# A change to a kernel

A Trainium2 kernel in raw Bass. Each change is traced through the code before it is run; then its result is given, and at the end why.

## The inputs

The reference program's inputs, by name, type and shape:

~~~text
x: float32 [4, 1024, 256]
ctx_1024: float32 [4, 77, 256]
mask_BxS2_bk0: bool [4, 77]
L0_attn_wq: float32 [1024, 256]
L0_attn_wk: float32 [1024, 256]
L0_attn_wv: float32 [1024, 256]
L0_attn_wo: float32 [256, 1024]
L0_xattn_Wq: float32 [256, 256]
L0_xattn_bq: float32 [256]
L0_xattn_Wkv: float32 [256, 512]
L0_xattn_bkv: float32 [512]
L0_xattn_Wo: float32 [256, 256]
L0_xattn_bo: float32 [256]
L0_ffn_w_red: float32 [256, 16]
L0_ffn_wg: float32 [8, 16]
L0_ffn_W1: float32 [8, 256, 512]
L0_ffn_b1: float32 [8, 512]
L0_ffn_W2: float32 [8, 512, 256]
L0_ffn_b2: float32 [8, 256]
L1_attn_W_qkv: float32 [256, 192]
L1_attn_b_qkv: float32 [192]
L1_attn_W_out: float32 [64, 256]
L1_attn_b_out: float32 [256]
L1_xattn_in_proj_weight: float32 [256, 768]
L1_xattn_in_proj_bias: float32 [768]
L1_xattn_out_proj_weight: float32 [256, 256]
L1_xattn_out_proj_bias: float32 [256]
L1_ffn_w_r: float32 [256, 1]
L1_ffn_b_r: float32 [1]
L1_ffn_W1: float32 [256, 1024]
L1_ffn_b1: float32 [1024]
L1_ffn_W2: float32 [1024, 256]
L1_ffn_b2: float32 [256]
~~~

## The kernel

This version passes the check below. Parts that the changes do not touch are left out, as marked.

~~~python
from contextlib import ExitStack
import concourse.bass as bass
from concourse import mybir
F32 = mybir.dt.float32
F32R = mybir.dt.float32r
BF16 = mybir.dt.bfloat16
I32 = mybir.dt.int32
ALU = mybir.AluOpType
ACT = mybir.ActivationFunctionType
AX = mybir.AxisListType
P = 128
D = 256
EPS = 1e-5
class Tally:
    def __init__(self, sems):
        self.sems = sems
# ... lines 17 to 20 left out
    def inc(self, name, n=1):
        self.count[name] = self.count.get(name, 0) + n
    def at(self, name, back=0):
        value = self.count.get(name, 0) - back
        if self.reg is not None and self.per.get(name, 0):
            assert value > 0 or self.mute, name
            return self.reg * self.per[name] + value
        return value
    def loop(self, eng, trips, body):
        start = dict(self.count)
        self.mute = True
        body(0)
        self.mute = False
        per = {k: v - start.get(k, 0) for k, v in self.count.items()}
        self.count = dict(start)
        with eng.Fori(0, trips) as reg:
            self.per, self.reg = per, reg
            body(reg)
        self.per = self.reg = None
        self.count = {k: start.get(k, 0) + trips * n for k, n in per.items()}
class Writer(Tally):
    def __init__(self, nc, eng, role, sems, weights=0):
        super().__init__(sems)
        self.nc, self.eng, self.role = nc, eng, role
        self.weights = weights
    def on(self, role):
        return self.role == role and not self.mute
    def wait(self, name, value):
        if isinstance(value, int) and value <= 0:
            return
        self.eng.wait_ge(self.sems[name], value)
# ... lines 52 to 59 left out
    def link(self, ins, name):
        if ins is not None:
            ins.then_inc(self.sems[name], 1)
        self.inc(name)
        if ins is not None:
            self.wait(name, self.at(name))
# ... lines 66 to 68 left out
        self.sems = []
# ... lines 70 to 78 left out
        self.sems.append(self.nc.alloc_semaphore(name=f"{self.tag}_{name}"))
        return self.sems[-1]
class Choice(Room):
    def __init__(self, nc, ctx, X, B, w_r, b_r, W1, b1, W2, b2):
        super().__init__(nc, ctx, "h")
        NT = X.shape[1]
        self.X, self.B, self.TB = X, B, NT // B
        self.S = S = self.TB * P
# ... lines 87 to 91 left out
        self.place = self.sb("place", [P, TB], I32)
# ... lines 93 to 106 left out
        self.before = self.sb("before", [P, TB + 1])
# ... lines 108 to 112 left out
        self.at = self.sb("at", [P, NT], I32)
# ... lines 114 to 120 left out
    def constants(self, eng):
# ... lines 122 to 124 left out
        eng.iota(self.place[:, :], [[P, self.TB]], base=0, channel_multiplier=1).then_inc(self.s["cst"], 1)
        eng.wait_ge(self.s["cst"], 4)
        eng.affine_select(out=self.trib[:, :], in_=self.trib[:, :], compare_op=ALU.is_ge, fill=0.0, base=-1,
                          pattern=[[1, P]], channel_multiplier=-1).then_inc(self.s["cst"], 1)
        eng.tensor_copy(self.li[:, :], self.place[:, :]).then_inc(self.s["cst"], 1)
# ... lines 130 to 136 left out
    def weigh(self, w, b, k):
# ... lines 138 to 140 left out
        if w.on("vector"):
# ... lines 142 to 144 left out
            w.eng.tensor_tensor(self.prod[:, :, :], self.X[:, t:t + 2, :], self.wrow[:, :].unsqueeze(1).to_broadcast([P, 2, D]),
                                ALU.mult).then_inc(self.s["pr"], 1)
            w.eng.wait_ge(self.s["pr"], n + 1)
# ... lines 148 to 192 left out
    def places(self, w, b):
        TB, k = self.TB, 5 * b
        cols = slice(b * TB, (b + 1) * TB)
        if w.on("vector"):
            w.eng.scalar_tensor_tensor(out=self.u[:, :], in0=self.li[:, :], scalar=self.before[:, TB:TB + 1],
                                       in1=self.before[:, 0:TB], op0=ALU.add, op1=ALU.subtract).then_inc(self.s["pd"], 1)
            w.eng.wait_ge(self.s["pd"], k + 1)
            w.eng.tensor_tensor(self.d0[:, :], self.before[:, 0:TB], self.u[:, :], ALU.subtract).then_inc(self.s["pd"], 1)
# ... lines 201 to 205 left out
            w.eng.tensor_copy(self.at[:, cols], self.dest[:, :]).then_inc(self.s["at"], 1)
# ... lines 207 to 227 left out
def layer0_self_attention(nc, x, wqT, wkT, wvT, woT, y):
    TOK = x.shape[0]
    HD = 64
    SEG = wqT.shape[1] // HD
    ROWS = SEG * HD
    GH = 4
    GT = GH * HD
    NG = TOK // GT
    KC = ROWS // P
    SCALE = HD ** -0.5
    RING = 4
    XB = 3
    with ExitStack() as ctx:
# ... lines 241 to 243 left out
        wvh, wvl = (m.sb(n, [P, 2, SEG * HD], F32R) for n in ("wvh", "wvl"))
        wo = m.sb("wo", [P, KC, D])
# ... lines 246 to 251 left out
        qhi, qlo, khi, klo = (m.sb(n, [P, 2, GH, 512], F32R) for n in ("qhi", "qlo", "khi", "klo"))
# ... lines 253 to 257 left out
        vd = m.sb("vd", [P, 2, KC, HD])
        pr = m.sb("pr", [P, RING, ROWS])
        total = m.sb("total", [P, 2, ROWS])
        nmax = m.sb("nmax", [P, 2, KC])
        nT = m.sb("nT", [KC, 2, P])
        rowmask = m.sb("rowmask", [KC, KC, P], mybir.dt.bfloat16)
# ... lines 264 to 267 left out
        oT = m.sb("oT", [P, 2, KC, P])
        res = m.sb("res", [P, 2, D])
        bst = m.sb("bst", [P, 2, 6])
        mv = m.sb("mv", [P, 2, 2])
# ... lines 272 to 275 left out
        idle = m.sb("idle", [1, 1])
        psS = m.ps("psS", [P, 2, 2, 512])
        psX = m.ps("psX", [P, 2, 512])
        psO = m.ps("psO", [P, 512])
        psM = m.ps("psM", [P, 512])
        names = ("cst", "cstv", "wq", "wk", "wv", "w", "x", "mi", "md", "ma", "xl", "wh", "wl", "mn", "ch", "a0", "a1", "b0", "b1", "bv", "mx", "mxr", "mt", "mb", "s", "e",
                 "ad", "pv", "nm", "rec", "ot", "var", "pl", "rstd", "y", "yo", "dv")
        sems = {n: m.sem(n) for n in names}
# ... lines 284 to 296 stand in the diff
            if w.on("sync"):
                row, slot = w.fixed(g % NG * GT), w.fixed(g % XB)
                w.waits(("var", w.at("var")), ("mi", w.at("mi")))
                w.eng.dma_start(xg[:, bass.ds(slot, 1), :, :],
                                x[bass.ds(row, GT), :].rearrange("(t p) c -> p t c", p=P)).then_inc(sems["x"], 16)
                w.eng.dma_start(xs[:, :, :], x[bass.ds(row, GT), :].rearrange("(t p) c -> p t c", p=P))\
                    .then_inc(sems["x"], 16)
            w.inc("x", 32)
# ... lines 305 to 309 left out
        def misc(w, what, G, buf, more=True, bank=None, back=(0, 0), fresh=False):
            kind = what[0]
            ps = psM if bank is None else bank
            if w.on("tensor"):
                w.wait("md", w.at("md", back[0]))
                w.wait("ma", w.at("ma", back[1]))
                if kind == "T":
# ... lines 317 to 321 left out
                elif kind in "QK":
# ... lines 323 to 329 left out
                elif kind == "V":
                    _, tt, c2 = what
                    w.wait("wl", 1)
                    w.wait("xl", w.at("xl"))
                    for n, (xp, wp) in enumerate(((xh, wvh), (xh, wvl), (xl, wvh))):
# ... lines 335 to 337 left out
                elif kind == "S":
                    w.wait("ad", w.at("ad", 3 if more else 0))
                    for q in range(2):
                        last = w.eng.matmul(ps[q * HD:(q + 1) * HD, :], ones[:, :], total[:, buf, q * 512:(q + 1) * 512],
                                            start=True, stop=True)
                elif kind == "O":
                    w.wait("w", 16)
                    w.wait("ot", w.at("ot"))
                    for c in range(KC):
                        last = w.eng.matmul(ps[:, 0:D], oT[:, buf, c, :], wo[:, c, :], start=c == 0, stop=c == KC - 1)
                last.then_inc(sems["mi"], 1)
            w.inc("mi")
            if kind == "T":
                if w.on("scalar"):
                    w.wait("mi", w.at("mi"))
                    w.wait("xl", w.at("xl"))
                    w.eng.activation(xT[:, :, :].rearrange("p a b -> p (a b)"), ps[:, :], ACT.Copy).then_inc(sems["ma"], 1)
                    w.eng.activation(xh[:, :, :].rearrange("p a b -> p (a b)"), ps[:, :], ACT.Copy).then_inc(sems["ma"], 1)
                if w.on("vector"):
                    w.wait("ma", w.at("ma", -2))
                    w.eng.tensor_tensor(xl[:, :, :].rearrange("p a b -> p (a b)"), xT[:, :, :].rearrange("p a b -> p (a b)"),
                                        xh[:, :, :].rearrange("p a b -> p (a b)").bitcast(F32), ALU.subtract).then_inc(sems["xl"], 1)
                w.inc("xl")
                w.inc("ma")
            elif kind in "QK":
# ... lines 363 to 365 left out
                def dst(t):
                    v = t[:, bass.ds(buf, 1), :, c * HD:(c + 1) * HD]
                    return v.rearrange("p b h t -> p (b h) t")
                if w.on("scalar"):
                    if what == ("Q", 0) and not fresh:
                        taken(w)
                    w.wait("mi", w.at("mi"))
                    w.eng.activation(dst(hi), src, ACT.Copy).then_inc(sems["ch"], 1)
                w.inc("ch")
                if w.on("vector"):
                    if what == ("Q", 0) and not fresh:
                        taken(w)
                    w.wait("ch", w.at("ch"))
                    w.eng.tensor_tensor(dst(lo), src, dst(hi).bitcast(F32), ALU.subtract).then_inc(sems["md"], 1)
            elif kind == "V":
                _, tt, c2 = what
                if w.on("scalar"):
                    w.wait("bv", w.at("bv"))
                    w.wait("mi", w.at("mi"))
                    w.eng.activation(vg[:, tt, c2 * 512:(c2 + 1) * 512], ps[:, :], ACT.Copy).then_inc(sems["ma"], 1)
            elif kind == "S":
                if w.on("vector"):
                    w.wait("mi", w.at("mi"))
                    w.eng.transpose(turned[:, :], ps[:, :]).then_inc(sems["md"], 1)
            elif kind == "O":
                if w.on("vector"):
                    w.wait("mi", w.at("mi"))
# ... lines 393 to 407 stand in the diff
                w.wait("var", w.at("var"))
                w.link(w.eng.tensor_tensor(rstd[:, buf, 0:1], mv[:, buf, 1:2], eps[:, :], ALU.add), "pl")
                w.link(w.eng.tensor_tensor(rstd[:, buf, 1:2], rstd[:, buf, 0:1], mhalf[:, :], ALU.pow), "pl")
                w.link(w.eng.tensor_tensor(rstd[:, buf, 2:3], mv[:, buf, 0:1], rstd[:, buf, 1:2], ALU.mult), "pl")
                w.eng.tensor_tensor(rstd[:, buf, 3:4], zero[:, :], rstd[:, buf, 2:3], ALU.subtract).then_inc(sems["rstd"], 1)
            else:
                w.inc("pl", 3)
            w.inc("rstd")
        def norm_out(w, G, buf):
            if w.on("scalar"):
                w.wait("rstd", w.at("rstd"))
                w.eng.activation(res[:, buf, :], res[:, buf, :], ACT.Identity, bias=rstd[:, buf, 3:4],
                                 scale=rstd[:, buf, 1:2]).then_inc(sems["y"], 1)
            w.inc("y")
            if w.on("sync"):
                row = w.fixed(G * GT + buf * P)
                w.waits(("y", w.at("y")))
                w.eng.dma_start(y[bass.ds(row, P), :], res[:, buf, :]).then_inc(sems["yo"], 16)
            w.inc("yo", 16)
        def build(w, gbuf, j, b):
            if w.on("sync"):
                gbuf = w.fixed(gbuf)
                w.waits(("md", w.at("md")), ("s", w.at("s")))
# ... lines 431 to 435 left out
            w.inc(f"a{b}", 8 * 16)
            w.inc(f"b{b}", 4 * 16)
        def build_v(w, j, b):
            if w.on("sync"):
                w.waits(("ma", w.at("ma")), ("pv", w.at("pv", 1)))
                tt, half = j // 2, j % 2
                for c2 in range(2):
                    w.eng.dma_start(vd[c2 * HD:(c2 + 1) * HD, b, :, :],
# ... lines 444 to 458 stand in the diff
            w.inc("mx")
            if w.on("vector"):
                w.wait("mx", w.at("mx"))
                w.eng.tensor_reduce(nmax[:, half, u:u + 1], psX[:, half, :], AX.X, ALU.max, negate=True)\
                    .then_inc(sems["mxr"], 1)
            w.inc("mxr")
        def max_rows(w, b):
            if w.on("tensor"):
                w.wait("mxr", w.at("mxr"))
                for half in range(2):
                    last = w.eng.transpose(psX[0:KC, 0, half * P:(half + 1) * P], nmax[:, half, :], ident[:, :])
                last.then_inc(sems["mt"], 1)
            w.inc("mt")
            if w.on("vector"):
# ... lines 473 to 485 stand in the diff
            if w.on("tensor"):
                if a == 0:
                    if kc == 0:
                        w.wait(f"b{b}", w.at(f"b{b}"))
                    w.wait("e", w.at("e", 1))
                elif kc == 0:
                    w.wait("mb", w.at("mb"))
                kt, qt = (kB, qB) if a else (kA, qA)
                for q in range(2):
                    last = w.eng.matmul(psS[:, half, q, :], kt[:, b, kc * P:(kc + 1) * P], qt[:, b, q * 512:(q + 1) * 512],
# ... lines 496 to 501 left out
            n = w.count.get("e", 0) % RING
            if w.on("scalar"):
                w.wait("s", w.at("s"))
                w.wait("pv", w.at("pv", {0: 3, 1: 2}.get(kc, 1 - kc % 2)))
                w.wait("ad", w.at("ad", 3 if kc in (0, 5, 6, 7) else 2))
                w.eng.activation(pr[:, n, :], psS[:, half, :, :].rearrange("p a b -> p (a b)"), ACT.Exp, scale=SCALE)\
                    .then_inc(sems["e"], 1)
            w.inc("e")
        def add_up(w, kc, buf):
            if kc == 0:
                return
            n = (w.count["e"] - 1) % RING
            if w.on("gpsimd"):
                w.wait("e", w.at("e"))
                if kc == 1:
# ... lines 517 to 519 left out
                first = pr[:, (n - 1) % RING, :] if kc == 1 else total[:, buf, :]
                w.eng.tensor_tensor(total[:, buf, :], first, pr[:, n, :], ALU.add).then_inc(sems["ad"], 1)
            w.inc("ad")
        def values(w, kc, b):
            n = w.count.get("pv", 0) % RING
            if w.on("tensor"):
                if kc == 0:
# ... lines 527 to 529 left out
                for q in range(2):
                    last = w.eng.matmul(psO[q * HD:(q + 1) * HD, :], vd[:, b, kc, :], pr[:, n, q * 512:(q + 1) * 512],
                                        start=kc == 0, stop=kc == KC - 1)
                last.then_inc(sems["pv"], 1)
            w.inc("pv")
        def take_out(w):
            if w.on("scalar"):
                w.wait("pv", w.at("pv"))
                w.wait("ot", w.at("ot"))
                w.eng.activation(oU[:, :], psO[:, :], ACT.Copy).then_inc(sems["nm"], 1)
            w.inc("nm")
        def turn_back(w):
            if w.on("vector"):
                w.wait("md", w.at("md"))
                w.wait("ot", w.at("ot"))
                w.link(w.eng.reciprocal(inv[:, :], turned[:, 0:512:32]), "dv")
                w.eng.transpose(rec[:, :], inv[:, :].unsqueeze(2).to_broadcast([P, 16, 32])).then_inc(sems["rec"], 1)
            else:
                w.inc("dv")
            w.inc("rec")
        def divide(w, j):
            if w.on("gpsimd"):
                w.wait("nm", w.at("nm"))
                w.wait("rec", w.at("rec"))
                w.eng.tensor_tensor(oT[:, j // 2, :, (j % 2) * HD:(j % 2 + 1) * HD],
# ... lines 555 to 590 stand in the diff
                        if old and kc == 5:
                            divide(w, (j - 1) % GH)
                    if p == 1:
                        piece("1")
                    if p in (1, 2):
                        values(w, 2 * p - 2, b)
                        values(w, 2 * p - 1, b)
                        if p == 1 and old:
                            misc(w, ("S",), G, (j + 1) % 2)
                        if p == 1 and more:
                            build_v(w, (j + 1) % GH, nb)
                    if p == 2:
                        under = piece("2")
                        if w.on("tensor") and (j, "2b") in SLOTS:
                            w.wait("mxr", w.at("mxr"))
                        piece("2b", bank=psX[:, 1, :], under=under)
                for kc in range(KC - 4, KC):
                    values(w, kc, b)
# ... lines 609 to 622 stand in the diff
            banks = [psS[:, i // 2, i % 2, :] for i in range(4)] + [psX[:, i, :] for i in range(2)] + [psM[:, :]]
            load_x(w, 0)
# ... lines 625 to 660 stand in the diff
        @block.sync
        def _(eng):
            w = walk(Writer(nc, eng, "sync", sems, weights=16))
            w.wait("yo", w.at("yo"))
        @block.gpsimd
        def _(eng):
            make_identity(eng, ident, sems["cst"])
            eng.memset(mhalf[:, :], -0.5).then_inc(sems["cst"], 1)
            eng.memset(eps[:, :], EPS).then_inc(sems["cst"], 1)
# ... lines 670 to 672 left out
            eng.affine_select(out=rowmask[:, :, :], in_=rowmask[:, :, :], compare_op=ALU.not_equal, fill=1.0, base=0,
                              pattern=[[-1, KC], [0, P]], channel_multiplier=1).then_inc(sems["cst"], 1)
# ... lines 675 to 677 left out
        def _(eng):
# ... lines 679 to 681 left out
            eng.wait_ge(sems["cstv"], 3)
            eng.memset(kB[0:KC, :, :].bitcast(F32), 1.0).then_inc(sems["cstv"], 1)
            eng.wait_ge(sems["cst"], 7)
            walk(Writer(nc, eng, "vector", sems))
        @block.scalar
        def _(eng):
            for t, src, n in ((wq, wqT, "wq"), (wk, wkT, "wk"), (pr[:, 0:2, :], wvT, "wv")):
                eng.dma_start(t if n == "wv" else t[:, :, :], src.rearrange("(a p) o -> p a o", p=P)).then_inc(sems[n], 16)
# ... lines 690 to 697 stand in the diff
            eng.wait_ge(sems["cst"], 2)
            eng.wait_ge(sems["cstv"], 4)
            walk(Writer(nc, eng, "tensor", sems))
def cross_attention(nc, tag, X, y, kv, w_q, b_q, w_k, b_k, w_v, b_v, w_o, b_o, mask, hall=None):
    B, TK, _ = kv.shape
    NT = X.shape[1]
    H, HD, R, NQ = 16, 16, 32, 4
    BT = 512
# ... lines 706 to 709 left out
    RB = 3
    NS = 16 * (4 if mask is not None else 3)
    K4 = NQ * TK
    with ExitStack() as ctx:
        m = Room(nc, ctx, tag)
        wq, wk = (m.sb(n, [P, 2, NQ * P]) for n in ("wq", "wk"))
        wv, wo = (m.sb(n, [P, 2, D]) for n in ("wv", "wo"))
# ... lines 717 to 735 left out
        E = m.sb("E", [TK, 2, NQ, BT])
# ... lines 737 to 741 left out
        res = m.sb("res", [P, 2, 2, D])
        bst = m.sb("bst", [P, 2, 2, 6])
        mv = m.sb("mv", [P, 2, 2, 2])
# ... lines 745 to 748 left out
        idle = m.sb("idle", [1, 1])
        psS = m.ps("psS", [P, NQ, 512])
        psO = m.ps("psO", [P, 512])
        psM = m.ps("psM", [P, RB, 512])
        names = ("cst", "cstv", "x", "cx", "wk", "wq", "wv", "wo", "mi", "m0", "m1", "m2", "k", "kf", "kb", "qr", "qm", "s",
                 "ex", "pv", "tk", "dv", "ot", "xb", "var", "pl", "rstd", "y")
        sems = {n: m.sem(n) for n in names}
        block = ctx.enter_context(nc.Block())
        came = {}
        def bank(w):
            return w.count.get("mi", 0) % RB
        def turn_context(w, cc):
            k = bank(w)
            if w.on("tensor"):
                w.wait(f"m{k}", w.at(f"m{k}"))
                w.wait("cx", 16)
                for b in range(B):
                    last = w.eng.transpose(psM[:, k, b * TK:(b + 1) * TK], cx[:, b, cc * P:(cc + 1) * P], ident[0:TK, 0:TK])
                last.then_inc(sems["mi"], 1)
            w.inc("mi")
            if w.on("scalar"):
                w.wait("mi", w.at("mi"))
                w.eng.activation(cxT[:, cc, :], psM[:, k, 0:B * TK], ACT.Copy).then_inc(sems[f"m{k}"], 1)
            w.inc(f"m{k}")
            came["cx", cc] = (f"m{k}", w.at(f"m{k}"))
        def turn_mask(w):
# ... lines 775 to 781 left out
            if w.on("vector"):
                w.wait("mi", w.at("mi"))
                w.eng.tensor_copy(mb[:, :], psM[0:TK, k, 0:B * P:P]).then_inc(sems[f"m{k}"], 1)
# ... lines 785 to 816 left out
        def context_values(w, half):
            k = bank(w)
            if w.on("tensor"):
                w.wait("wv", 32)
# ... lines 821 to 828 left out
            if w.on("vector"):
                w.wait("wv", 32)
# ... lines 831 to 874 left out
        def largest(w, n, c, tt):
            b = n // BB
            k = bank(w)
            if w.on("tensor"):
                if n == 0 and tt == 0:
                    w.wait("kb", 4 * c + 4)
                w.wait("qr", 4 * n + c + 1)
                w.wait(f"m{k}", w.at(f"m{k}"))
                w.eng.matmul(psM[:, k, 0:K4], qR[:, n % 2, c, tt * P:(tt + 1) * P],
                             kblk[:, c, b, :, :].rearrange("p i k -> p (i k)"), start=True, stop=True).then_inc(sems["mi"], 1)
            w.inc("mi")
            if w.on("vector"):
                w.wait("mi", w.at("mi"))
                w.eng.tensor_reduce(nmx[:, tt, 4 * c:4 * c + 4], psM[:, k, 0:K4].rearrange("p (i k) -> p i k", k=TK), AX.X, ALU.max,
                                    negate=True).then_inc(sems[f"m{k}"], 1)
            w.inc(f"m{k}")
            came["max", tt] = (f"m{k}", w.at(f"m{k}"))
        def turn_max(w, n):
# ... lines 893 to 900 left out
            if w.on("scalar"):
                w.wait("mi", w.at("mi"))
                w.wait("qm", w.at("qm"))
                w.eng.activation(nT[:, :], psM[0:H, k, :], ACT.Copy).then_inc(sems[f"m{k}"], 1)
# ... lines 905 to 962 left out
        def add_bias(w, n, half):
            if w.on("gpsimd"):
                if n == 0 and half == 0:
                    w.wait("wo", 32)
                w.wait("var", w.at("var", 1))
# ... lines 968 to 971 left out
        def outputs(w, n, half):
# ... lines 973 to 985 left out
            if w.on("vector"):
# ... lines 987 to 996 left out
                w.eng.bn_aggr(mv[:, half, 1, :], bst[:, half, 1, :]).then_inc(sems["var"], 1)
# ... lines 998 to 1001 left out
            if w.on("gpsimd"):
                if n or half:
                    w.wait("y", w.at("y"))
                w.wait("var", w.at("var"))
# ... lines 1006 to 1008 left out
                w.eng.tensor_tensor(rstd[:, half, 3, :], zero[:, :], rstd[:, half, 2, :], ALU.subtract).then_inc(sems["rstd"], 1)
# ... lines 1010 to 1019 left out
        def rank(w, b):
            k = bank(w)
            if w.on("tensor"):
                w.wait(f"m{k}", w.at(f"m{k}"))
                hall.rank(w, b, psM[:, k, :]).then_inc(sems["mi"], 1)
            w.inc("mi")
            if w.on("vector"):
                w.wait("mi", w.at("mi"))
                w.eng.tensor_copy(hall.before[:, :], psM[:, k, 0:hall.TB + 1]).then_inc(sems[f"m{k}"], 1)
# ... lines 1029 to 1152 left out
        def _(eng):
# ... lines 1154 to 1157 left out
            eng.dma_start(wv[:, :, :], w_v.rearrange("(a p) o -> p a o", p=P)).then_inc(sems["wv"], 16)
            eng.dma_start(bv[:, :], b_v.partition_broadcast(P)).then_inc(sems["wv"], 16)
# ... lines 1160 to 1214 left out
def sort_by_expert(nc, X, xT, w_red, wg, score, pos, rows, xs):
    NT = X.shape[1]
    E, G = wg.shape
# ... lines 1218 to 1220 left out
    with ExitStack() as ctx:
# ... lines 1222 to 1236 left out
        first = m.sb("first", [P, E])
# ... lines 1238 to 1247 left out
        at = m.sb("at", [P, NT, E])
# ... lines 1249 to 1260 left out
        sems = {n: m.sem(n) for n in names}
# ... lines 1262 to 1272 left out
        def turn(w, k):
# ... lines 1274 to 1283 left out
            if w.on("scalar") and on_scalar(k):
                w.wait("tr", k + 1)
                w.eng.activation(dst, src, ACT.Copy).then_inc(sems["xa"], 1)
# ... lines 1287 to 1289 left out
        def shrink(w, s):
# ... lines 1291 to 1300 left out
            if w.on("scalar"):
                w.wait("r", s + 1)
                w.eng.activation(xr[:, s, :], psR[:, s, :], ACT.Copy).then_inc(sems["re"], 1)
# ... lines 1304 to 1317 left out
        def _(eng):
            eng.wait_ge(sems["wz"], 1)
            eng.dma_start(wr[:, :, 0:G], w_red.rearrange("(a p) g -> p a g", p=P)).then_inc(sems["w"], 16)
# ... lines 1321 to 1327 left out
        def _(eng):
            make_identity(eng, ident, sems["cst"])
            eng.memset(half[:, :], 0.5).then_inc(sems["cst"], 1)
            for e in range(E):
                eng.memset(first[:, e:e + 1], float(E - e)).then_inc(sems["cst"], 1)
# ... lines 1333 to 1350 left out
        def _(eng):
            eng.preload_act_table(ACT.Exp)
            w = Writer(nc, eng, "scalar", sems)
            for k in range(PAIRS):
                turn(w, k)
                if k == PAIRS // 2:
                    w.wait("nt", 1)
                    eng.activation(wnT[:, :], psW[:, 0:E], ACT.Copy).then_inc(sems["nte"], 1)
# ... lines 1359 to 1381 left out
        def _(eng):
# ... lines 1383 to 1398 left out
            w.link(eng.tensor_copy(nums[:, :], ints[:, :]), "dv")
            w.wait("l", 8)
            logit = psT[:, :, 0:NT // 4 * E].rearrange("p q (t e) -> p q t e", e=E)
            w.link(eng.tensor_reduce(mx[:, :].rearrange("p (q t) -> p q t", q=4), logit, AX.X, ALU.max), "dv")
            eng.tensor_tensor(lg[:, :, :].rearrange("p (q t) e -> p q t e", q=4), logit,
                              spread(mx).rearrange("p (q t) e -> p q t e", q=4), ALU.subtract).then_inc(sems["lgd"], 1)
            w.wait("lgd", 1)
            w.link(eng.tensor_scalar(hit0[:, :, :], lg[:, :, :], 0.0, None, ALU.is_equal), "dv")
            w.link(eng.tensor_tensor(hit1[:, :, :], hit0[:, :, :], first[:, :].unsqueeze(1).to_broadcast([P, NT, E]), ALU.mult), "dv")
            w.link(eng.tensor_reduce(hm[:, :], hit1[:, :, :], AX.X, ALU.max), "dv")
            eng.tensor_tensor(hit[:, :, :], hit1[:, :, :], spread(hm), ALU.is_equal).then_inc(sems["hit"], 1)
            w.wait("ex", 1)
            w.link(eng.tensor_reduce(sm[:, :], ex[:, :, :], AX.X, ALU.add), "dv")
            w.link(eng.reciprocal(score[:, :], sm[:, :]), "dv")
            w.wait("mm", 1)
            w.link(eng.tensor_copy(tot[:, :, :].rearrange("p t e -> p (t e)"), psR[:, 0, 0:NT * E]), "dv")
            w.link(eng.tensor_copy(scan[:, 0, 0:1, :], tot[:, 0:1, :]), "dv")
            w.link(eng.tensor_tensor(scan[:, 0, 1:, :], tot[:, 1:, :], tot[:, 0:NT - 1, :], ALU.add), "dv")
            k, reach = 0, 2
            while reach < NT:
                eng.tensor_copy(scan[:, 1 - k, 0:reach, :], scan[:, k, 0:reach, :]).then_inc(sems["dv"], 1)
                w.inc("dv")
                w.link(eng.tensor_tensor(scan[:, 1 - k, reach:, :], scan[:, k, reach:, :], scan[:, k, 0:NT - reach, :], ALU.add), "dv")
# ... lines 1422 to 1424 left out
            w.link(eng.tensor_reduce(tiles[:, :], over[:, :, :], AX.X, ALU.add), "dv")
            w.link(eng.tensor_copy(ends[:, 0:1], tiles[:, 0:1]), "dv")
            for e in range(1, E):
                w.link(eng.tensor_tensor(ends[:, e:e + 1], ends[:, e - 1:e], tiles[:, e:e + 1], ALU.add), "dv")
            w.link(eng.tensor_tensor(base[:, :], ends[:, :], tiles[:, :], ALU.subtract), "dv")
            w.link(eng.tensor_scalar(base[:, :], base[:, :], float(P), None, ALU.mult), "dv")
            w.link(eng.tensor_tensor(at[:, :, :], scan[:, k, :, :], tot[:, :, :], ALU.subtract), "dv")
# ... lines 1432 to 1434 left out
            w.link(eng.tensor_tensor(at[:, :, :], at[:, :, :], base[:, :].unsqueeze(1).to_broadcast([P, NT, E]), ALU.add), "dv")
            w.link(eng.tensor_tensor(at[:, :, :], at[:, :, :], hit[:, :, :], ALU.mult), "dv")
            w.link(eng.tensor_reduce(posf[:, :], at[:, :, :], AX.X, ALU.add), "dv")
# ... lines 1438 to 1440 left out
            w.link(eng.tensor_reduce(rowf[:, :, 1], past[:, :, :], AX.X, ALU.add), "dv")
            w.link(eng.tensor_scalar(rowf[:, :, 1], rowf[:, :, 1], float(E - 1), None, ALU.min), "dv")
            w.link(eng.tensor_scalar(rowf[:, :, 0], rowf[:, :, 1], float(P), nums[:, NJ + NT:], ALU.mult, ALU.add), "dv")
            w.link(eng.tensor_copy(rows[:, :, :], rowf[:, :, :]), "dv")
            w.wait("pos", 1)
def chosen_mlp(nc, X, hall, back, out):
    B, TB, S, KEEP = hall.B, hall.TB, hall.S, hall.KEEP
# ... lines 1448 to 1450 left out
    GR = 4
    with ExitStack() as ctx:
# ... lines 1453 to 1460 left out
        res = m.sb("res", [P, 2, GR, D])
        bst = m.sb("bst", [P, 2, GR, 6])
        mv = m.sb("mv", [P, 2, GR, 2])
        rs = m.sb("rs", [P, 2, 2, GR])
        nb = m.sb("nb", [P, 2, GR])
        mhalf = m.sb("mhalf", [P, 1])
        eps = m.sb("eps", [P, 1])
        idle = m.sb("idle", [1, 1])
# ... lines 1469 to 1474 left out
        sems = {n: m.sem(n) for n in names}
        block = ctx.enter_context(nc.Block())
        def rank(w, b):
# ... lines 1478 to 1480 left out
            if w.on("vector"):
                w.wait("rk", b - 1)
                w.eng.tensor_copy(hall.before[:, :], psP[:, 0:TB + 1]).then_inc(sems["cp"], 1)
# ... lines 1484 to 1489 left out
        def turn(w, b):
# ... lines 1491 to 1497 left out
            for cc in range(2):
                if w.on("scalar"):
                    w.wait("tr", b + 1)
                    w.eng.activation(xT[:, cc, b * KEEP:(b + 1) * KEEP], psT[:, cc, :], ACT.Copy).then_inc(sems["xt"], 1)
# ... lines 1502 to 1516 left out
        def down(w, b, i):
# ... lines 1518 to 1532 left out
            if w.on("sync"):
                w.wait("od", n + 1)
                w.eng.dma_start(back[b][i * P:(i + 1) * P, :], ob[:, b % 2, i, :]).then_inc(sems[f"st{b}"], 16)
# ... lines 1536 to 1543 left out
        def pick(w, b, t):
            n = b * TB + t
            if w.on("scalar"):
                w.eng.wait_ge(hall.s["sel"], 2 * b + 2)
                w.wait(f"g{t}", 16 * (b + 1))
                w.eng.activation(og[:, t, :], og[:, t, :], ACT.Copy, scale=hall.sel[:, n:n + 1]).then_inc(sems["pk"], 1)
        def add(w, b, k, pair):
            q = (2 * b + k) % 2
            first = b * TB + k * GR
            if w.on("vector"):
# ... lines 1554 to 1560 left out
                for i in (2 * pair, 2 * pair + 1):
                    w.wait("sum", first + i + 1)
                    w.eng.bn_stats(bst[:, q, i, :], res[:, q, i, :]).then_inc(sems["bn"], 1)
                if pair:
                    w.wait("var", first)
                    w.wait("bn", first + GR)
                    w.eng.memset(idle[:, :], 0.0)
                    for i in range(GR):
                        w.eng.bn_aggr(mv[:, q, i, :], bst[:, q, i, :]).then_inc(sems["var"], 1)
        def root(w, b, k):
            q = (2 * b + k) % 2
            if w.on("gpsimd"):
                w.wait("var", (2 * b + k + 1) * GR)
                w.wait("y", (2 * b + k - 1) * GR)
                w.link(w.eng.tensor_tensor(rs[:, q, 0, :], mv[:, q, :, 1], eps[:, :].to_broadcast([P, GR]), ALU.add), "pl")
                w.eng.tensor_tensor(rs[:, q, 1, :], rs[:, q, 0, :], mhalf[:, :].to_broadcast([P, GR]), ALU.pow)\
                    .then_inc(sems["rstd"], 1)
        def shift(w, b, k):
            q = (2 * b + k) % 2
            if w.on("vector"):
                w.wait("rstd", 2 * b + k + 1)
                w.eng.scalar_tensor_tensor(out=nb[:, q, :], in0=mv[:, q, :, 0], scalar=-1.0, in1=rs[:, q, 1, :],
                                           op0=ALU.mult, op1=ALU.mult).then_inc(sems["nb"], 1)
        def normed(w, b, k):
            q = (2 * b + k) % 2
            row = (b * TB + k * GR) * P
            if w.on("scalar"):
                w.wait("nb", 2 * b + k + 1)
# ... lines 1589 to 1714 left out
def layer1_self_attention(nc, X, xT, w_qkv, b_qkv, w_out, b_out, B):
    NT = X.shape[1]
    TB = NT // B
    S = TB * P
    HD = w_out.shape[0]
    KC = S // P
    SCALE = HD ** -0.5
    NW = 16 * 7
    with ExitStack() as ctx:
# ... lines 1724 to 1735 left out
        pr = m.sb("pr", [P, 2, S])
# ... lines 1737 to 1745 left out
        res = m.sb("res", [P, 2, 2, D])
        bst = m.sb("bst", [P, 2, 2, 6])
        mv = m.sb("mv", [P, 2, 2, 2])
# ... lines 1749 to 1752 left out
        idle = m.sb("idle", [1, 1])
        psS = m.ps("psS", [P, 2, 2, 512])
# ... lines 1755 to 1758 left out
        sems = {n: m.sem(n) for n in names}
        block = ctx.enter_context(nc.Block())
        came = {}
        def bank(w):
# ... lines 1763 to 1833 left out
        def largest(w, b, u):
            k, d = bank(w), b % 2
            if w.on("tensor"):
                if u == 0:
                    w.wait(*came["q", b])
                    w.wait(*came["k", b, 0])
                    w.wait(*came["k", b, 1])
                w.wait(f"m{k}", w.at(f"m{k}"))
                w.eng.matmul(psX[:, k, :], qA[:, d, (u // 2) * P:(u // 2 + 1) * P], kA[:, d, (u % 2) * 512:(u % 2 + 1) * 512],
                             start=True, stop=True).then_inc(sems["mi"], 1)
            w.inc("mi")
            if w.on("vector"):
                w.wait("mi", w.at("mi"))
                w.eng.tensor_reduce(mxs[:, u // 2, u % 2:u % 2 + 1], psX[:, k, :], AX.X, ALU.max).then_inc(sems[f"m{k}"], 1)
            w.inc(f"m{k}")
# ... lines 1849 to 1853 left out
                w.link(w.eng.tensor_reduce(mall[:, :], mxs[:, :, :], AX.X, ALU.max), "dv")
                w.link(w.eng.tensor_scalar(m16[:, 0:KC], mall[:, :], -1.0, None, ALU.mult), "dv")
# ... lines 1856 to 1905 left out
        def divide(w, b):
            if w.on("scalar"):
                w.wait("pv", w.at("pv"))
                w.wait("ot", w.at("ot"))
                w.eng.activation(oU[:, :], psO[:, :, :].rearrange("p a b -> p (a b)"), ACT.Copy).then_inc(sems["nm"], 1)
# ... lines 1911 to 1920 left out
        def add_bias(w, b, i):
            if w.on("gpsimd"):
                w.wait("var", w.at("var", 1))
# ... lines 1924 to 1927 left out
        def outputs(w, b, i):
# ... lines 1929 to 1937 left out
            if w.on("vector"):
# ... lines 1939 to 1948 left out
                w.eng.bn_aggr(mv[:, h, 1, :], bst[:, h, 1, :]).then_inc(sems["var"], 1)
# ... lines 1950 to 1953 left out
            if w.on("gpsimd"):
                w.wait("y", 2 * (b * TB // 2 + i - 1))
                w.wait("var", w.at("var"))
# ... lines 1957 to 1959 left out
                w.eng.tensor_tensor(rstd[:, h, 3, :], zero[:, :], rstd[:, h, 2, :], ALU.subtract).then_inc(sems["rstd"], 1)
# ... lines 1961 to 2066 left out
        def _(eng):
# ... lines 2068 to 2070 left out
            for off in (0, KC):
                eng.affine_select(out=rowmask[:, :, :], in_=rowmask[:, :, :], compare_op=ALU.not_equal, fill=1.0,
                                  base=-off, pattern=[[-1, KC], [0, P]], channel_multiplier=1).then_inc(sems["cst"], 1)
# ... lines 2074 to 2101 left out
def expert_mlps(nc, xs, rows, W1, b1, W2, b2, os):
    E, _, H = W1.shape
    NJ = rows.shape[1]
    HC = H // P
    SLOTS = 4
# ... lines 2107 to 2109 left out
    with ExitStack() as ctx:
# ... lines 2111 to 2116 left out
        at = m.sb("at", [P, SLOTS, 2], I32)
# ... lines 2118 to 2121 left out
        idle = m.sb("idle", [1, 1])
# ... lines 2123 to 2126 left out
        sems = {n: m.sem(n) for n in ("cst", "w", "x0", "x1", "w0", "w1", "w2", "w3", "cp", "id", "tr", "xt", "h", "he", "o", "od", "st0", "st1")}
# ... lines 2128 to 2134 left out
        def fetch(w, j, slot):
            if w.on("gpsimd"):
# ... lines 2137 to 2141 left out
                w.eng.tensor_tensor(idle[:, :], one[:, :], one[:, :], ALU.add).then_inc(sems["id"], 1)
# ... lines 2143 to 2164 left out
        def up(w, slot, ahead=0):
            par = slot % 2
            if w.on("tensor"):
                w.wait(f"w{slot}", w.at(f"w{slot}"))
                w.wait("xt", w.at("xt", ahead))
# ... lines 2170 to 2203 left out
        def tile(w, j, slot, left=SLOTS):
# ... lines 2205 to 2251 left out
def add_experts(nc, X, xT, score, pos, os, hall):
    NT = X.shape[1]
    GR = 4
    NG = NT // GR
    with ExitStack() as ctx:
# ... lines 2257 to 2259 left out
        res = m.sb("res", [P, 2, GR, D])
        bst = m.sb("bst", [P, 2, GR, 6])
        mv = m.sb("mv", [P, 2, GR, 2])
        rs = m.sb("rs", [P, 2, 2, GR])
        nb = m.sb("nb", [P, 2, GR])
        mhalf = m.sb("mhalf", [P, 1])
        eps = m.sb("eps", [P, 1])
        idle = m.sb("idle", [1, 1])
        psT = m.ps("psT", [P, 4, 512])
        names = ["cst", "sum", "bn", "var", "pl", "rstd", "nb", "y", "tr", "xa", "xv"] + [f"g{t}" for t in range(NT)]
        sems = {n: m.sem(n) for n in names}
# ... lines 2271 to 2275 left out
        def add(w, j):
            q = j % 2
            if w.on("vector"):
                w.wait("y", (j - 1) * GR)
                for i in range(GR):
# ... lines 2281 to 2284 left out
                    if i:
                        w.wait("sum", t)
                        w.eng.bn_stats(bst[:, q, i - 1, :], res[:, q, i - 1, :]).then_inc(sems["bn"], 1)
                w.wait("sum", (j + 1) * GR)
                w.eng.bn_stats(bst[:, q, GR - 1, :], res[:, q, GR - 1, :]).then_inc(sems["bn"], 1)
                w.wait("var", j * GR)
                w.wait("bn", (j + 1) * GR)
                w.eng.memset(idle[:, :], 0.0)
                for i in range(GR):
                    w.eng.bn_aggr(mv[:, q, i, :], bst[:, q, i, :]).then_inc(sems["var"], 1)
        def root(w, j):
            q = j % 2
            if w.on("gpsimd"):
                w.wait("var", (j + 1) * GR)
                w.wait("y", (j - 1) * GR)
                w.link(w.eng.tensor_tensor(rs[:, q, 0, :], mv[:, q, :, 1], eps[:, :].to_broadcast([P, GR]), ALU.add), "pl")
                w.eng.tensor_tensor(rs[:, q, 1, :], rs[:, q, 0, :], mhalf[:, :].to_broadcast([P, GR]), ALU.pow)\
                    .then_inc(sems["rstd"], 1)
        def shift(w, j):
            q = j % 2
            if w.on("vector"):
                w.wait("rstd", j + 1)
                w.eng.scalar_tensor_tensor(out=nb[:, q, :], in0=mv[:, q, :, 0], scalar=-1.0, in1=rs[:, q, 1, :],
                                           op0=ALU.mult, op1=ALU.mult).then_inc(sems["nb"], 1)
        def normed(w, j):
            q = j % 2
            if w.on("scalar"):
                w.wait("nb", j + 1)
# ... lines 2313 to 2315 left out
        def turn(w, j):
            for h in range(2):
                bank = 2 * (j % 2) + h
# ... lines 2319 to 2329 left out
                if h == 0 and w.on("scalar"):
                    w.wait("tr", n + 1)
                    w.eng.activation(dst, src, ACT.Copy).then_inc(sems["xa"], 1)
# ... lines 2333 to 2381 left out
def two_layers(nc, a, out):
    B, TK, _ = a["ctx"].shape
    TOK = a["x"].shape[0]
    NT = TOK // P
    E = a["L0_ffn_W1"].shape[0]
# ... lines 2387 to 2422 left out
    for n, (wq, bq, wk, bk, wv, bv, wo, bo) in cross.items():
# ... lines 2424 to 2445 left out
~~~

## The check

Each version is built for the chip and then run in the instruction-level simulator with its race detector on. The run must end, and the outputs must be finite and agree with the reference within bounds. A version can fail by a data race, a semaphore race, a deadlock, NaN or inf, wrong values, a read of memory that it has not written, or a refusal by the build. The simulator fills memory that was never written with NaN and refuses most reads of bytes that still belong to an earlier tile. The race detector takes semaphore waits and drains, with what follows from them, as order. Queue order serves between TensorE's matmuls and transposes, except in the row-tile case below; on another engine it does not order a compute instruction's write after an earlier compute instruction's read, whatever the distance. It also counts as data races, when nothing orders them, two engines on one PSUM bank and 32-partition quadrant, reads included; two matmuls from different row tiles of one tiling mode into one bank and quadrant; and two Pool instructions in which different Q7 cores both read or both write the same 16 partitions, the cores being counted from each operand's start partition. A wait on an engine's compute instruction covers its earlier compute instructions. Most reads of SBUF or PSUM bytes last written under another tensor's name are refused, padding included.

## Change 1, to the kernel above

~~~diff
--- before.py
+++ after.py
@@ -284,13 +284,13 @@
         block = ctx.enter_context(nc.Block())
         def task_list():
             slots = dict(zip(PLACES, QK, strict=True))
-            slots[0, "3"] = slots[2, "3b"] = ("O",)
+            slots[0, "3d"] = slots[2, "3b"] = ("O",)
             slots[2, "3"] = ("T",)
             for n, place in enumerate(((0, "k6"), (1, "k1"), (2, "k6"), (2, "k7"))):
                 slots[place] = ("V", n // 2, n % 2)
             return slots
         QK = [("Q", c) for c in range(KC)] + [("K", c) for c in range(KC)]
-        PLACES = [(3, "1"), (3, "3"), (3, "3b"), (3, "3c"), (3, "3d"), (0, "1"), (0, "3b"), (0, "3c"),
+        PLACES = [(3, "1"), (3, "3"), (3, "3b"), (3, "3c"), (3, "3d"), (0, "1"), (0, "3"), (0, "3b"),
                   (1, "1"), (1, "3"), (1, "3b"), (1, "3c"), (1, "3d"), (2, "1"), (2, "2"), (2, "2b")]
         SLOTS = task_list()
         def load_x(w, g):
@@ -393,15 +393,16 @@
                     w.wait("yo", w.at("yo"))
                     xr = xg[:, bass.ds(G % XB, 1), buf, :].rearrange("p a c -> p (a c)")
                     w.eng.tensor_tensor(res[:, buf, :], ps[:, 0:D], xr, ALU.add).then_inc(sems["md"], 1)
-                    w.wait("md", w.at("md", -1))
-                if w.on("vector"):
-                    w.link(w.eng.bn_stats(bst[:, buf, :], res[:, buf, :]), "dv")
-                    w.eng.memset(idle[:, :], 0.0)
-                    w.eng.bn_aggr(mv[:, buf, :], bst[:, buf, :]).then_inc(sems["var"], 1)
-                else:
-                    w.inc("dv")
-                w.inc("var")
             w.inc("ma" if kind in "TV" else "md")
+        def moments(w, buf):
+            if w.on("vector"):
+                w.wait("md", w.at("md"))
+                w.link(w.eng.bn_stats(bst[:, buf, :], res[:, buf, :]), "dv")
+                w.eng.memset(idle[:, :], 0.0)
+                w.eng.bn_aggr(mv[:, buf, :], bst[:, buf, :]).then_inc(sems["var"], 1)
+            else:
+                w.inc("dv")
+            w.inc("var")
         def root(w, buf):
             if w.on("gpsimd"):
                 w.wait("y", w.at("y"))
@@ -444,15 +445,14 @@
                                     vg[half * HD:(half + 1) * HD, tt, c2 * 512:(c2 + 1) * 512]
                                     .rearrange("p (k d) -> p k d", d=HD)).then_inc(sems["bv"], 16)
             w.inc("bv", 2 * 16)
-        def largest(w, i, b, back=(0, 0)):
+        def largest(w, i, b, back=None):
             u, half = i // 2, i % 2
             if w.on("tensor"):
                 if i == 0:
                     w.wait(f"a{b}", w.at(f"a{b}"))
                     w.wait("mn", w.at("mn"))
-                if i in (0, 13):
-                    w.wait("md", w.at("md", back[0]))
-                    w.wait("ma", w.at("ma", back[1]))
+                if back is not None:
+                    w.wait("md", w.at("md", back))
                 w.wait("mxr", w.at("mxr", 1))
                 w.eng.matmul(psX[:, half, :], qA[:, b, u * P:(u + 1) * P], kA[:, b, half * 512:(half + 1) * 512],
                              start=True, stop=True).then_inc(sems["mx"], 1)
@@ -473,13 +473,15 @@
                 w.wait("mt", w.at("mt"))
                 w.link(w.eng.tensor_copy(nT[:, 0, :], psX[0:KC, 0, 0:P]), "dv")
                 w.eng.tensor_tensor(nT[:, 1, :], nT[:, 0, :], psX[0:KC, 0, P:2 * P], ALU.min).then_inc(sems["mn"], 1)
-                w.wait("mn", w.at("mn", -1))
+            else:
+                w.inc("dv")
+            w.inc("mn")
+        def masked(w, b):
+            if w.on("vector"):
+                w.wait("mn", w.at("mn"))
                 w.eng.tensor_tensor(qB[0:KC, b, :].rearrange("p (u q) -> p u q", q=P),
                                     nT[:, 1, :].unsqueeze(1).to_broadcast([KC, KC, P]), rowmask[:, :, :], ALU.mult)\
                     .then_inc(sems["mb"], 1)
-            else:
-                w.inc("dv")
-            w.inc("mn")
             w.inc("mb")
         def scores(w, kc, b, a):
             half = kc % 2
@@ -555,36 +557,48 @@
                                     oU[:, :].rearrange("p (c t) -> p c t", t=HD),
                                     rec[:, :].rearrange("p (c t) -> p c t", t=HD), ALU.mult).then_inc(sems["ot"], 1)
             w.inc("ot")
-        def group(w, G, first=False, last=False):
+        def group(w, G, first=False, left=2):
+            last = left == 0
             for j in range(GH):
                 more = not (last and j == GH - 1)
                 b, nb = j % 2, (j + 1) % 2
                 old = not (first and j == 0)
                 def step(i):
-                    if more:
-                        before = SLOTS.get(((j - 1) % GH, "3d")) if i == 0 else None
-                        largest(w, i, nb, back=(int(before is not None and before[0] in "QK"), int(before == ("T",))))
+                    if not more:
+                        return
+                    before = (j - 1) % GH
+                    back = None
+                    if (i == 0 and (before, "3c") in SLOTS) or (i == 1 and (before, "3c") not in SLOTS):
+                        back = int((before, "3d") in SLOTS)
+                    if i == 13 and (j, "2b") in SLOTS:
+                        back = 0
+                    largest(w, i, nb, back)
                 def piece(where, bank=None, under=(0, 0)):
                     task = SLOTS.get((j, where))
-                    if task is None or (last and task[0] != "O") or (not old and task[0] == "O"):
+                    ahead = 2 if task == ("T",) or j == 3 else 1
+                    if task is None or (not old if task[0] == "O" else ahead > left):
                         return under
                     if task[0] == "O":
                         misc(w, task, G - (j == 0), 1 if j == 0 else 0, bank=bank, back=under)
                     else:
-                        ahead = 2 if task[0] == "T" or j == 3 else 1
                         misc(w, task, G + ahead, (G + ahead) % 2, bank=bank, back=under)
-                    return (under[0], under[1] + 1) if task[0] in "TV" else (under[0] + 1, under[1])
+                    return under[0] + int(task[0] in "QKO"), under[1] + {"T": 2, "V": 1}.get(task[0], 0)
                 for p in range(KC // 2):
                     for kc in (2 * p, 2 * p + 1):
                         scores(w, kc, b, 0)
                         step(2 * kc)
                         scores(w, kc, b, 1)
                         add_up(w, kc, j % 2)
-                        if kc == 2 and j % 2 == 1 and not (first and j == 1):
+                        outs = j % 2 == 1 and not (first and j == 1)
+                        if outs and kc == 2:
+                            root(w, 1 if j == 1 else 0)
+                        if outs and kc == 5:
                             norm_out(w, G - (j == 1), 1 if j == 1 else 0)
                         if kc == KC - 1 and not (last and j >= 2):
                             build(w, (G + (j + 2) // GH) % 2, (j + 2) % GH, b)
                         step(2 * kc + 1)
+                        if outs and kc == 1:
+                            moments(w, 1 if j == 1 else 0)
                         piece(f"k{kc}")
                         if old and kc == 4:
                             turn_back(w)
@@ -609,14 +623,17 @@
                 take_out(w)
                 if more:
                     max_rows(w, nb)
+                rest_first = left > 0 and SLOTS.get((j, "3"), ("T",))[0] in "QK"
+                if more and not rest_first:
+                    masked(w, nb)
                 first_d, first_a = under = piece("3")
+                if more and rest_first:
+                    masked(w, nb)
                 under = piece("3b", bank=psX[:, 1, :], under=under)
                 if w.on("tensor") and (j, "3c") in SLOTS:
                     w.wait("mn", w.at("mn"))
                 under = piece("3c", bank=psX[:, 0, :], under=under)
                 piece("3d", under=(under[0] - first_d, under[1] - first_a))
-                if j % 2 == 0 and old:
-                    root(w, 1 if j == 0 else 0)
                 if j == 1 and not last:
                     load_x(w, G + 2)
         def walk(w):
@@ -625,36 +642,45 @@
             misc(w, ("T",), 0, 0)
             load_x(w, 1)
             for i in range(2 * KC):
+                if i == KC and w.on("scalar"):
+                    w.wait("wv", 16)
+                    w.eng.activation(wvh[:, :, :], pr[:, 0:2, :], ACT.Copy).then_inc(sems["wh"], 1)
+                if i == KC and w.on("vector"):
+                    w.wait("wv", 16)
+                    w.wait("wh", 1)
+                    w.eng.tensor_tensor(wvl[:, :, :], pr[:, 0:2, :], wvh[:, :, :].bitcast(F32), ALU.subtract)\
+                        .then_inc(sems["wl"], 1)
                 misc(w, ("QK"[i // KC], i % KC), 0, 0, bank=banks[i % 7], back=(min(i, 6), 0), fresh=True)
             build(w, 0, 0, 0)
             build(w, 0, 1, 1)
-            if w.on("vector"):
-                w.wait("wh", 1)
-                w.wait("wv", 16)
-                w.eng.tensor_tensor(wvl[:, :, :], pr[:, 0:2, :], wvh[:, :, :].bitcast(F32), ALU.subtract)\
-                    .then_inc(sems["wl"], 1)
             for tt in range(2):
                 for c2 in range(2):
                     misc(w, ("V", tt, c2), 0, 0, bank=banks[2 * tt + c2], back=(0, 2 * tt + c2))
             build_v(w, 0, 0)
-            misc(w, ("T",), 1, 1)
             if w.role == "tensor":
                 w.wait("md", w.at("md"))
-                w.wait("ma", w.at("ma"))
+            ahead = [t for t, place in zip(QK, PLACES, strict=True) if place[0] == 3]
             for i in range(2 * KC):
                 largest(w, i, 0)
+                if i == 3:
+                    misc(w, ("T",), 1, 1)
+                if i >= 5 and i % 2 and ahead:
+                    n = (i - 5) // 2
+                    misc(w, ahead.pop(0), 1, 1, bank=psS[:, n // 2, n % 2, :] if n < 4 else psM[:, :], back=(min(n, 4), 0),
+                         fresh=True)
             max_rows(w, 0)
-            for n, (i, task) in enumerate((i, t) for i, t in enumerate(QK) if PLACES[i][0] == 3):
-                misc(w, task, 1, 1, bank=psS[:, n // 2, n % 2, :] if n < 4 else psM[:, :], back=(min(n, 4), 0), fresh=True)
+            masked(w, 0)
             if w.role == "tensor":
                 w.wait("md", w.at("md"))
             group(w, 0, first=True)
-            w.loop(w.eng, NG - 2, lambda i: group(w, i + 1))
-            group(w, NG - 1, last=True)
+            w.loop(w.eng, NG - 3, lambda i: group(w, i + 1))
+            group(w, NG - 2, left=1)
+            group(w, NG - 1, left=0)
             misc(w, ("S",), NG - 1, 1, more=False)
             turn_back(w)
             divide(w, GH - 1)
             misc(w, ("O",), NG - 1, 1)
+            moments(w, 1)
             root(w, 1)
             norm_out(w, NG - 1, 1)
             return w
@@ -690,8 +716,6 @@
             eng.dma_start(wo[:, :, :], woT.rearrange("(c p) e -> p c e", p=P)).then_inc(sems["w"], 16)
             eng.preload_act_table(ACT.Exp)
             eng.wait_ge(sems["cstv"], 4)
-            eng.wait_ge(sems["wv"], 16)
-            eng.activation(wvh[:, :, :], pr[:, 0:2, :], ACT.Copy).then_inc(sems["wh"], 1)
             walk(Writer(nc, eng, "scalar", sems))
         @block.tensor
         def _(eng):
~~~

### Trace

1. The diff, hunk by hunk.
 - Task table: O of j=0 goes from "3" to "3d". The Q/K places (0,"3b"),(0,"3c") become (0,"3"),(0,"3b"), so (0,"3c") is now empty.
 - `misc` kind O: the statistics leave it and become `moments` (bst, mv, "dv", "var").
 - `largest`: `back` becomes None or one number, with an "md" wait only if given (psX banks).
 - `max_rows`: the qB write becomes `masked` ("mn", "mb").
 - `group`: new `left`, `step`, `piece` rules; `root`, `norm_out`, `moments` moved to kc 2, 5, 1; `masked` before or after piece "3".
 - `walk`: wvh/wvl formed at i == KC; T and the ahead tasks mixed into the first `largest` run; the loop has NG-3 trips and two tails follow.
 - Scalar block: the wvh copy is removed together with its "wv" wait.

2. Table sizes. QK has 16 entries. PLACES has (3: 1,3,3b,3c,3d) = 5, (0: 1,3,3b) = 3, (1: 1,3,3b,3c,3d) = 5, (2: 1,2,2b) = 3, total 16. `strict=True` holds. Q5, Q6, Q7 land in (0,"1"), (0,"3"), (0,"3b"). O at (0,"3d") does not collide with any of them.

3. wvh/wvl. Scalar waits "wv" 16 and copies pr[:, 0:2] to wvh, incrementing "wh". Vector waits "wv" and "wh", then writes wvl and increments "wl". V's matmul waits "wl" 1, and it comes after i == KC in `walk`. The first Exp into pr waits "s", which comes from TensorE after its wait on "wl", and "wl" implies "wh". Both reads of pr are therefore ordered before that write. This closes.

4. Prologue banks. T at i == 3 goes to psM with back (0,0), so all "md" and "ma" are met first. The ahead tasks n=0..3 use the four psS banks, last read by V's scalar copies. Their back for "ma" is 0, which waits for all of those copies. n=4 uses psM, with back 4 on "md" and 0 on "ma", so T's copies are covered. For psX, TensorE waits "md" in full before `largest` 0. This closes.

5. `moments`. It waits `w.at("md")` at kc 1 of j=1 or 3, after O's add (0,"3d") or (2,"3b"). `link` orders bn_stats before bn_aggr. `root` at kc 2 waits "var" in the lines shown, `norm_out` at kc 5 waits "rstd". The next O write to res waits "yo", which follows "y". This closes.

6. `masked`. It waits "mn", so nT is complete. The old readers of qB[nb] are earlier TensorE matmuls. "mn" follows "mt", which a later TensorE transpose increments, and a wait on an engine's compute instruction covers its earlier compute instructions. This closes.

7. `piece` arithmetic. T now counts 2 in "ma", matching its two increments. At j=2, "3" is T, giving under (0,2), and "3b" O in psX bank 1 waits "md" in full. At j=0, "3" gives (1,0), "3b" gives (2,0), and "3d" gets (2-1, 0) = (1,0), so O in psM waits for Q6's "md", the last psM user. This closes in a steady group.

8. psX bank 1 after "3b". The next writer there is `largest` i=1 (half = 1) of the following j. Does its wait cover the "3b" evacuation? For before = 0, (0,"3c") is not in SLOTS, so i=1 gets `back = int((before, "3d") in SLOTS)` = 1. In a steady group, let "md" be N after S. Then Q6 makes N+1, Q7 makes N+2 and O makes N+3, ignoring constant offsets. Nothing adds to "md" before step(1) of j=1. The wait is N+2, which is Q7's subtraction. Correct there.

9. Middle and other cases of the same rule. For before = 2: "3b" is O, "3c" and "3d" are empty, and i=1 waits "md" with back 0. For before = 1 and 3: "3c" and "3d" are in the table, so i=0 waits with back 1, which covers "3c" and hence the earlier "3b". In the last group Q6 and Q7 are skipped, so the looser count harms nothing. i=13 at j=2 waits with back 0 after "2b". All these close.

10. The first group, j=0. `old` is False. In `piece`, an O task with `not old` returns at once, so `(0,"3d")` adds no "md". Q6 and Q7 have ahead = 1 and left = 2, so `ahead > left` is False and both run. Let "md" before piece "3" be M. Q6 makes M+1, Q7 makes M+2, and it stays M+2. At step(1) of j=1 the test still looks only at SLOTS, so back = 1 and the wait is M+1. That is Q6's subtraction, not Q7's.

11. Does anything else order Q7's reads of psX[:, 1, :] before that matmul? The readers are scalar's Copy ("ch") and vector's subtraction ("md" M+2). After Q7's matmuls TensorE passes these waits:
 - "3c" is absent, so that "mn" wait is not issued, and "3d" issues nothing.
 - scores(0, b=1, a=0): "b1", whose DMA was built in the prologue, and "e" with back 1, the Exp of kc 6.
 - largest 0: "a0", filled by the build at kc 7 of j=0, which took "md" before Q6; and "mn", which precedes `masked`.
 - back is None for i=0, so there is no "md" wait. "mxr" with back 1 reaches only a reduction that is ahead of Q7 on vector.
 - scores(0, b=1, a=1): "mb". For j=0 `rest_first` is True, so `masked` stands on vector after piece "3" and before piece "3b". "mb" covers Q6's subtraction but not Q7's.
 - largest 1: "md" M+1, and "mxr" with back 1. That count includes largest 0 minus one, so it is the previous round's last reduction, also ahead of Q7 on vector.

 None of them follows Q7's subtraction. The lines left out of `scores` sit after its matmul call and cannot be read here; the printed waits give no cover.

12. Consequence. In group 0, j=1, `largest` i=1 writes psX[:, 1, :] on TensorE while VectorE, and possibly ScalarE, may still read Q7's result from that bank in all quadrants. The Trainium skill's PSUM page says such cross-engine access to one bank and quadrant must be semaphore-guarded and that the hardware does not arbitrate. Before the change, i=0 waited "md" in full whenever "3d" held no task, so the new table-based count is what opened the gap.

13. Remaining places. The loop body in steady groups is uniform, and the tails left=1 and left=0 only skip tasks. Skipped tasks with back 1 at the last group's start (before = 3) protect nothing live. No wait there asks for a value beyond what is produced, and no deadlock appears.

14. Weighing. One fault stands: a missing order between Q7's evacuation of psX bank 1 and the next `largest` matmul in the first group. It depends on no data and no semaphore wait closes it, so the race detector should report it there, before any wrong value reaches the output. The forecast is a data race.

Verdict before the run: it fails with a data race (chance of passing: 6 in 100).

### Result

The version failed with a data race.

~~~text
PsumBankConflict: PSUM bank conflict (core 0): PE WRITE(a_psX) and the earlier Activation READ(a_psX) both use PSUM bank 5, partitions 0-31, and nothing orders them: the earlier instruction is Activation instruction #47 and engine PE is only synchronized with Activation instructions through #46.
Prior Instruction I-2625 : ACT Activation wait:S[a_mi]>=31 out=[dt.float32r@a_qhi_set+2496:[[4096, 128], [512, 4], [1, 64]]] in=[dt.float32@a_psX_set+512:[[1024, 128], [1, 256]], 0, 1, 0] func=ActivationFunctionType.Copy  update:S[a_ch]++1
Current Instruction I-3907 :  PE Matmult wait:S[a_mxr]>=32 out=[dt.float32@a_psX_set+512:[[1024, 128], [1, 512]]] in=[dt.float32r@a_kA_set+512:[[2048, 128], [1, 512]], dt.float32r@a_qA_set:[[2048, 128], [1, 128]]] start_tensor_calc=True stop_tensor_calc=True tile_size=(128, 128) tile_position=(0, 0)  update:S[a_mx]++1
~~~

## Why change 1 failed

Another version passed the same check. Against the failing version:

~~~diff
--- before.py
+++ after.py
@@ -569,7 +569,7 @@
                     before = (j - 1) % GH
                     back = None
                     if (i == 0 and (before, "3c") in SLOTS) or (i == 1 and (before, "3c") not in SLOTS):
-                        back = int((before, "3d") in SLOTS)
+                        back = int((before, "3d") in SLOTS and not (first and j == 1))
                     if i == 13 and (j, "2b") in SLOTS:
                         back = 0
                     largest(w, i, nb, back)
~~~

The message pins both instructions. The read is Activation `a_psX_set+512`, bank 1 of psX. It writes `a_qhi_set+2496`, and 2496 = 2048 + 7·64, so it is Q7's copy for buffer 1. The write is `largest` i=1 for u=0 in j=1 of the first group.

In that group, j=0 has `old` False, so `piece("3d")` returns before `misc` and adds no "md". Q6 and Q7 raise "md" to M+1 and M+2. `step(1)` of j=1 still computes `back = int((before, "3d") in SLOTS)` = 1. TensorE waits for M+1, Q6's subtraction, which follows only Q6's copy. That fits "only synchronized with Activation instructions through #46" (that #46 is Q6's copy is likely). The printed wait `S[a_mxr]>=32` is 16 + 16 + 1 − 1 and reaches only the previous round's last reduction, which is ahead of Q7 on vector. In later groups, except the last, which skips Q6 and Q7, O makes M+3, and back 1 gives M+2.

The repair's `and not (first and j == 1)` makes back 0. The wait is then M+2, Q7's subtraction, which itself waits "ch". This is a real order, hence a cure.

The deciding rule, two engines on one bank and quadrant, is in the message and on the Trainium skill's PSUM page. That page says the hardware does not arbitrate, and that colliding reads mostly return wrong data. A chip could be harmed if the two overlap in time. Not run.

The trace in hindsight. The forecast was right. Step 10 decided it: the skipped O leaves "md" at M+2 while back 1 asks for M+1. Step 11 then walked TensorE's other waits and found none past Q7. Recounting "e" (8 − 1 = 7, the Exp of kc 6) and "mxr" (33 − 1 = 32, as printed) agrees.



Step 11 rested partly on left-out lines of `scores`; the message settles that they give no cover. Step 12's "possibly ScalarE" is the pair reported. VectorE's subtraction was equally unordered by the same count, though the message does not name it.

To carry over. When a wait's `back` is computed from a task table while some tasks are skipped in some groups, recount the semaphore in the first and last groups, where a skipped task makes the same offset point at an earlier instruction.
